# A change to a kernel

A Trainium2 kernel in raw Bass. Each change is traced through the code before it is run; then its result is given, and at the end why.

## The inputs

From the reference program:

~~~python
kernel_name = 'mk_macaron_d1_jaxref_r4_074989'
_drawn_inputs = setup_inputs
def setup_inputs(seed: int=0):
    np.random.seed(seed)
    _w = jnp.asarray
    def _L0_attn_setup():
        import jax, jax.numpy as jnp
        import numpy as np
        B, S, D, H = (4, 512, 256, 16)
        DH = D // H
        key = jax.random.key(seed)
        ks = jax.random.split(key, 9)
        sc = 0.02
        return {'x': jax.random.normal(ks[0], (B, S, D), jnp.float32), 'WQ': jax.random.normal(ks[1], (D, D), jnp.float32) * sc, 'bQ': jax.random.normal(ks[2], (D,), jnp.float32) * sc, 'WK': jax.random.normal(ks[3], (D, D), jnp.float32) * sc, 'bK': jax.random.normal(ks[4], (D,), jnp.float32) * sc, 'WV': jax.random.normal(ks[5], (D, D), jnp.float32) * sc, 'bV': jax.random.normal(ks[6], (D,), jnp.float32) * sc, 'WO': jax.random.normal(ks[7], (DH, D), jnp.float32) * sc, 'bO': jax.random.normal(ks[8], (D,), jnp.float32) * sc}
    _L0_attn_in = _L0_attn_setup()
    def _L0_ffn_setup():
        import jax, jax.numpy as jnp
        import numpy as np
        N_EXPERTS = 16
        TOP_K = 4
        HIDDEN = 256
        INTER = 128
        B, S = (2, 256)
        key = jax.random.key(seed)
        k1, k2, k3, k4, k5 = jax.random.split(key, 5)
        return {'hidden_states': jax.random.normal(k1, (B, S, HIDDEN), dtype=jnp.float32), 'gate_w': jax.random.normal(k2, (N_EXPERTS, HIDDEN), dtype=jnp.float32) * 0.02, 'w1': jax.random.normal(k3, (N_EXPERTS, HIDDEN, INTER), dtype=jnp.float32) * 0.02, 'w3': jax.random.normal(k4, (N_EXPERTS, HIDDEN, INTER), dtype=jnp.float32) * 0.02, 'w2': jax.random.normal(k5, (N_EXPERTS, INTER, HIDDEN), dtype=jnp.float32) * 0.02}
    _L0_ffn_in = _L0_ffn_setup()
    _d = {'L0_attn_x': _L0_attn_in['x'], 'L0_attn_WQ': _L0_attn_in['WQ'], 'L0_attn_bQ': _L0_attn_in['bQ'], 'L0_attn_WK': _L0_attn_in['WK'], 'L0_attn_bK': _L0_attn_in['bK'], 'L0_attn_WV': _L0_attn_in['WV'], 'L0_attn_bV': _L0_attn_in['bV'], 'L0_attn_WO': _L0_attn_in['WO'], 'L0_attn_bO': _L0_attn_in['bO'], 'L0_ffn_gate_w': _L0_ffn_in['gate_w'], 'L0_ffn_w1': _L0_ffn_in['w1'], 'L0_ffn_w3': _L0_ffn_in['w3'], 'L0_ffn_w2': _L0_ffn_in['w2']}
    _x0 = _d['L0_attn_x']
    _d['L0_attn_x'] = jax.random.normal(jax.random.fold_in(jax.random.key(seed), 1), (4, 1024, 256), dtype=_x0.dtype)
    del _x0
    return _d
def setup_inputs(seed=0):
    import zlib
    import numpy as np
    out = dict(_drawn_inputs(seed))
    spreads = {}
    factors = {'L0_attn_WQ': 8.0,
     'L0_attn_bQ': 8.0,
     'L0_attn_WK': 8.0,
     'L0_attn_bK': 8.0,
     'L0_attn_WV': 6.879,
     'L0_attn_bV': 8.0,
     'L0_attn_WO': 5.379,
     'L0_ffn_gate_w': 8.0,
     'L0_ffn_w1': 8.0,
     'L0_ffn_w3': 8.0,
     'L0_ffn_w2': 8.0}
    for name, (base, spread) in spreads.items():
        noise = np.random.default_rng([zlib.crc32(name.encode()), seed]).standard_normal(out[name].shape)
        drawn = base * np.exp(spread * noise) if base else spread * noise
        out[name] = jnp.asarray(drawn.astype(out[name].dtype))
    for name, factor in factors.items():
        out[name] = (out[name] * factor).astype(out[name].dtype)
    return out
~~~

## The kernel

This version passes the check below. Parts that the changes do not touch are left out, as marked.

~~~python
from contextlib import ExitStack
import concourse.bass as bass
from concourse import mybir
F32 = mybir.dt.float32
F32R = mybir.dt.float32r
BF16 = mybir.dt.bfloat16
U32 = mybir.dt.uint32
I32 = mybir.dt.int32
ALU = mybir.AluOpType
ACT = mybir.ActivationFunctionType
AX = mybir.AxisListType
P = 128
B, S, D = 4, 1024, 256
TOKENS = B * S
TILES = TOKENS // P
KT = D // P
CHUNK_TILES = 4
CHUNK = CHUNK_TILES * P
# ... lines 19 to 36 left out
H, DH = 16, 16
# ... lines 38 to 40 left out
HALF = 512
EPS = 1e-5
NEG = -1.0e30
Q_PART = [0, 0, 1, 0, 2, 1]
K_PART = [0, 1, 0, 2, 0, 1]
SROWS = DH * len(Q_PART)
MROWS = 2
class Steps:
    def __init__(self, eng, sem):
        self.eng, self.sem, self.n, self.base = eng, sem, 0, 0
    def then(self, ins, alone=False):
        ins.then_inc(self.sem, 1)
        self.n += 1
        self.eng.wait_ge(self.sem, self.base + self.n)
        if alone:
            self.eng.sem_inc(self.sem, 1)
            self.n += 1
class Norm:
    def __init__(self, nc, ctx, name):
        def sb(n, shape, dt):
            return ctx.enter_context(nc.sbuf_tensor(f"{name}_{n}", shape, dt, side="right"))
        def sem(n):
            return ctx.enter_context(nc.semaphore(f"{name}_{n}"))
# ... lines 64 to 74 left out
        self.turned = ctx.enter_context(nc.psum_tensor(f"{name}_turned", [P, 2, HALF], F32))
# ... lines 76 to 82 left out
    def vector_stats(self, dve, steps, x_res, c, tiles):
        for j in tiles:
            ins = dve.bn_stats(self.stats[:, j, :], x_res[:, bass.ds(c * CHUNK_TILES + j, 1), :])
        if CHUNK_TILES - 1 not in tiles:
            return
        steps.then(ins, alone=True)
# ... lines 89 to 91 left out
        dve.tensor_scalar(self.veps[:, :], self.mv[:, :, 1], EPS, None, ALU.add).then_inc(self.veps_ready, 1)
# ... lines 93 to 98 left out
    def vector_rstd(self, dve, steps, k):
# ... lines 100 to 102 left out
        steps.then(dve.tensor_scalar(self.fix[:, :], self.fix[:, :], -0.5, 1.5, ALU.mult, ALU.add))
        steps.then(dve.tensor_tensor(self.rstd[:, :], self.root[:, :], self.fix[:, :], ALU.mult))
        dve.wait_ge(self.xt_ready, k * CHUNK_TILES + 2)
    def vector_apply(self, dve, x_res, c, tiles):
        for j in tiles:
            dve.tensor_scalar(self.xn[:, j, :].rearrange("p (a d) -> p a d", a=1),
                              x_res[:, bass.ds(c * CHUNK_TILES + j, 1), :],
                              self.mv[:, j, 0:1], self.rstd[:, j:j + 1],
                              ALU.subtract, ALU.mult).then_inc(self.xn_ready, 1)
    def tensor_turn(self, pe, ident, j, k):
        pe.wait_ge(self.xn_ready, k * CHUNK_TILES + j + 1)
        pe.wait_ge(self.xt_ready, k * CHUNK_TILES + j + 1)
        for h in range(KT):
            ins = pe.transpose(self.turned[:, j % 2, h * P:(h + 1) * P], self.xn[:, j, h * P:(h + 1) * P], ident[:, :])
        ins.then_inc(self.turned_ready, 1)
    def scalar_start(self, act):
        act.sem_inc(self.xt_ready, 2)
# ... lines 120 to 132 left out
def three_passes(pe, out, a_hi, a_lo, b_hi, b_lo, first, last):
    pe.matmul(out, a_hi, b_hi, start=first, stop=False)
# ... lines 135 to 138 left out
def ffn(nc, name, nth, scattered, row_gathered, gate_t, x_in, x_res, ident, before_b, ones_b, gate_w, w1, w3, w2, xs_dram, ys_dram, out):
    with ExitStack() as ctx:
        def sb(n, shape, dt):
            return ctx.enter_context(nc.sbuf_tensor(f"{name}_{n}", shape, dt))
        def ps(n, shape):
            return ctx.enter_context(nc.psum_tensor(f"{name}_{n}", shape, F32))
        def sem(n):
            return ctx.enter_context(nc.semaphore(f"{name}_{n}"))
# ... lines 147 to 184 left out
        base = sb("base", [P, E, BT], F32)
        row = sb("row", [P, BT, E], F32)
# ... lines 187 to 206 left out
        f_ps = ps("f_ps", [P, HALF])
        xt_ps = ps("xt_ps", [P, 2, HALF])
        gu_ps = ps("gu_ps", [P, 2, 2, GU])
        at_ps = ps("at_ps", [P, HALF])
# ... lines 211 to 278 left out
        def _(sp):
# ... lines 280 to 289 left out
            def load_x(c):
                x_view = x_in.rearrange("b (j p) d -> b p j d", p=P)
                sp.dma_start(x_res[:, c * BT:(c + 1) * BT, :], x_view[c]).then_inc(x_loaded[c], 16)
# ... lines 293 to 341 left out
            if out is not None:
                out_view = out.rearrange("b (j p) d -> b p j d", p=P)
                def store_out(b, first):
                    js = slice(first, first + CHUNK_TILES)
                    sp.dma_start(out_view[b][:, js, :], x_res[:, b * BT + js.start:b * BT + js.stop, :]).then_inc(stored, 16)
                sp.wait_ge(o_added, 2 * E)
                store_out(0, 0)
                for b in range(1, BLOCKS):
                    for first in range(0, BT, CHUNK_TILES):
                        sp.wait_ge(combined, TOP_K * ((b - 1) * BT + first + CHUNK_TILES))
                        store_out(b, first)
# ... lines 353 to 356 left out
        def _(pool):
# ... lines 358 to 409 left out
        def _(act):
# ... lines 411 to 415 left out
            def normalize(b, i):
# ... lines 417 to 422 left out
                act.activation(xn[:, b % 2, i, :], x_res[:, b * BT + i, :], ACT.Identity, bias=nmr[:, b % 2, i:i + 1],
                               scale=rstd[:, b % 2, i:i + 1]).then_inc(xn_ready, 1)
# ... lines 425 to 521 left out
        def _(dve):
# ... lines 523 to 531 left out
            def early_stats(b):
                if x_in is not None:
                    dve.wait_ge(x_loaded[b], 16)
                for i in range(BT // 2):
                    dve.bn_stats(stats[:, i, :], x_res[:, b * BT + i, :])
            def late_stats(b):
                for i in range(BT // 2, BT):
                    ins = dve.bn_stats(stats[:, i, :], x_res[:, b * BT + i, :])
# ... lines 540 to 543 left out
                dve.tensor_scalar(veps[:, :], mv[:, :, 1], EPS, None, ALU.add).then_inc(veps_ready, 1)
            def inverse_root(b):
# ... lines 546 to 548 left out
                steps.then(dve.tensor_scalar(fix[:, :], fix[:, :], -0.5, 1.5, ALU.mult, ALU.add))
# ... lines 550 to 570 left out
            def compare(b):
# ... lines 572 to 574 left out
                steps.then(dve.tensor_reduce(n_above[:, :], above[:, :, :], AX.X, ALU.add))
            def choose(b):
                for i in range(BT):
                    ins = dve.tensor_tensor_scan(place[:, i, :], ones[:, 0:E], equal[:, i, :], n_above[:, i:i + 1],
                                                 ALU.mult, ALU.add)
# ... lines 580 to 584 left out
                dve.tensor_tensor(chosen[:, :, :], above[:, :, :], equal[:, :, :], ALU.add).then_inc(chosen_ready, 1)
            def weigh(b):
# ... lines 587 to 589 left out
                steps.then(dve.tensor_reduce(total[:, :], expo[:, :, :], AX.X, ALU.add))
# ... lines 591 to 595 left out
            def count(b):
# ... lines 597 to 599 left out
                steps.then(dve.tensor_tensor_scan(flat[:, 1:E * BT + 1], ones[:, :], counts[:, :, :].rearrange("p e i -> p (e i)"),
                                                  0.0, ALU.mult, ALU.add))
# ... lines 602 to 606 left out
                steps.then(dve.tensor_reduce(n_tiles[:, :], over[:, :, :], AX.X, ALU.add))
                steps.then(dve.tensor_tensor_scan(tile_ends[:, 1:E + 1], ones[:, 0:E], n_tiles[:, :], 0.0, ALU.mult, ALU.add))
            def place_rows(b):
                steps.then(dve.scalar_tensor_tensor(shift[:, :], tile_ends[:, 0:E], float(P), counted[:, 0:E, 0],
                                                    ALU.mult, ALU.subtract))
                steps.then(dve.tensor_tensor(base[:, :, :], counted[:, 0:E, :],
                                             shift[:, :].rearrange("p (e a) -> p e a", a=1).broadcast_to([P, E, BT]), ALU.add))
                dve.scalar_tensor_tensor(row[:, :, :], f_ps[:, 0:P].rearrange("p (i e) -> p i e", e=E), 1.0,
                                         base[:, :, :].rearrange("p e i -> p i e"), ALU.add, ALU.add).then_inc(prefix_taken, 1)
# ... lines 616 to 621 left out
            def place_experts(b):
# ... lines 623 to 625 left out
                steps.then(dve.tensor_reduce(expert_f[:, :], passed[:, :, :], AX.X, ALU.add))
                dve.tensor_scalar(expert_of[:, b % 2, :], expert_f[:, :], float(E - 1), None, ALU.min).then_inc(expert_ready, 1)
            def place_scores(b):
# ... lines 629 to 634 left out
                steps.then(dve.tensor_reduce(weight[:, b, :, :], same[:, :, :, :], AX.X, ALU.add))
# ... lines 636 to 640 left out
            def combine(b, i, late):
                for k in range(2 * late, 2 * late + 2):
                    for j in range(2):
# ... lines 644 to 648 left out
                        x = x_res[:, b * BT + i + j, :]
                        dve.scalar_tensor_tensor(x, gathered[:, t % G_RING, k, :], weight[:, b, i + j, k:k + 1],
                                                 x, ALU.mult, ALU.add).then_inc(combined, 1)
# ... lines 652 to 673 left out
            def add_dense(k, j):
                c, e = divmod(k, E)
                dve.wait_ge(o_ready, 2 * k + j + 1)
                for i in range(half_tiles):
# ... lines 678 to 680 left out
                    ins = dve.scalar_tensor_tensor(x_res[:, t, :], y_ps[:, j, i, :], dense_score[:, t, e:e + 1],
                                                   x_res[:, t, :], ALU.mult, ALU.add)
# ... lines 683 to 734 left out
        def _(pe):
            def turn(b, i):
# ... lines 737 to 742 left out
                for h in range(KT):
                    ins = pe.transpose(to[:, h * P:(h + 1) * P], xn[:, b % 2, i, h * P:(h + 1) * P], ident[:, :])
# ... lines 745 to 751 left out
            def count_before(b):
                pe.wait_ge(chosen_ready, b + 1)
                flat = chosen[:, :, :].rearrange("p i e -> p (i e)")
                pe.matmul(f_ps[:, 0:P], before_b[:, :], flat, start=True, stop=True)
                pe.matmul(f_ps[:, P:2 * P], ones_b[:, :], flat, start=True, stop=True).then_inc(prefix_ready, 1)
# ... lines 757 to 798 left out
            def turn_slots(n):
# ... lines 800 to 804 left out
                for j in range(tiles_of(n)):
                    for h in range(KT):
                        at = (j * KT + h) * P
                        ins = pe.transpose(xt_ps[:, n % 2, at:at + P], xs[:, n % XS_RING, j, h * P:(h + 1) * P], ident[:, :])
# ... lines 809 to 826 left out
            def turn_act(n):
# ... lines 828 to 830 left out
                for j in range(tiles_of(n)):
                    ins = pe.transpose(at_ps[:, j * P:(j + 1) * P], act_f[:, n % 2, j * INTER:(j + 1) * INTER], ident[:, :])
# ... lines 833 to 843 left out
            if x_in is not None:
                pe.wait_ge(gate_loaded, 16)
                for h in range(KT):
                    ins = pe.transpose(y_ps[:, 1, 0, h * E:(h + 1) * E], gate_rows[:, h * P:(h + 1) * P], ident[0:E, 0:E])
# ... lines 848 to 900 left out
class Rows:
    def __init__(self, nc, ctx, parts):
        self.nc, self.parts = nc, parts
        self.q = [ctx.enter_context(nc.sbuf_tensor(f"q_rows{q}", [P, QUAD, S], BF16)) for q in range(QUADS)]
        self.k = [ctx.enter_context(nc.sbuf_tensor(f"k_rows{q}", [P, QUAD, S], BF16)) for q in range(QUADS)]
        self.loaded = [ctx.enter_context(nc.semaphore(f"qk_loaded{q}")) for q in range(QUADS)]
        self.load_dmas = len(K_PART) + len(Q_PART)
        self.load_incs = 16 * self.load_dmas
    def load(self, sp, b, q, which):
        for g in which:
            rows, i, order = (self.k, 1, K_PART) if g < len(K_PART) else (self.q, 0, Q_PART)
            g %= len(K_PART)
            src = self.parts[i, order[g], q * QUAD * DH:(q + 1) * QUAD * DH, bass.ds(b * S, S)]
            sp.dma_start(rows[q][g * DH:(g + 1) * DH, :, :],
                         src.rearrange("(h d) t -> d h t", d=DH)).then_inc(self.loaded[q], 16)
def project(nc, norm, x_res, v_res, ident, weights, biases, parts, rows, done_with):
    with ExitStack() as ctx:
        def sb(n, shape, dt):
            return ctx.enter_context(nc.sbuf_tensor(f"proj_{n}", shape, dt))
        def sem(n):
            return ctx.enter_context(nc.semaphore(f"proj_{n}"))
# ... lines 922 to 928 left out
        qk_ps = ctx.enter_context(nc.psum_tensor("proj_qk_ps", [P, 4, HALF], F32))
        v_ps = ctx.enter_context(nc.psum_tensor("proj_v_ps", [P, 2, HALF], F32))
# ... lines 931 to 946 left out
        def _(sp):
# ... lines 948 to 955 left out
            def store(c, load=None):
                for i in range(4):
                    if load is not None and i:
                        rows.load(sp, 0, load, range(4 * i - 4, 4 * i))
# ... lines 960 to 962 left out
            first = S // CHUNK
            for c in range(first):
                store(c)
            for done in stored:
                sp.wait_ge(done, 16 * (first + 1))
            for c in range(first, first + QUADS):
                store(c, c - first)
            with sp.Fori(first + QUADS, CHUNKS) as c:
# ... lines 971 to 974 left out
        def _(act):
            for done in stored:
                act.sem_inc(done, 16)
# ... lines 978 to 1007 left out
        def _(pool):
# ... lines 1009 to 1011 left out
            pool.sem_inc(third_ready, 4)
# ... lines 1013 to 1024 left out
        def _(dve):
            steps = Steps(dve, steps_sem)
            dve.sem_inc(v_free, 2)
            dve.memset(v_res[:, :, :, DH:DH + 1], 1.0)
            def stats(k):
                norm.vector_stats(dve, steps, x_res, k, range(CHUNK_TILES))
            def apply(k):
                norm.vector_rstd(dve, steps, k)
                norm.vector_apply(dve, x_res, k, range(CHUNK_TILES))
            def rest_of(c, i):
                dve.wait_ge(first_ready, c * 4 + i + 1)
                dve.wait_ge(third_ready, c * 4 + i + 1)
                dve.scalar_tensor_tensor(rest[:, i, :], qk_ps[:, i, :], bias_cols[:, i // 2, i % 2:i % 2 + 1],
                                         cut[:, i, 0, :], ALU.add, ALU.subtract).then_inc(rest_ready, 1)
            def take_values(c, v):
                dve.wait_ge(v_ready, c * 2 + v + 1)
                dve.tensor_tensor(v_res[:, bass.ds(c * CHUNK_TILES + 2 * v, 2), :, 0:DH],
                                  v_ps[:, v, :].rearrange("p (j h d) -> p j h d", j=2, h=H),
                                  bias_v[:, :, :].rearrange("p j (h d) -> p j h d", h=H),
                                  ALU.add).then_inc(v_free, 1)
            dve.sem_inc(rest_ready, 4)
# ... lines 1046 to 1068 left out
            with dve.Fori(0, CHUNKS - 2) as c:
                steps.base = c * per
# ... lines 1071 to 1074 left out
        @block.tensor
        def _(pe):
            def project_chunk(c, more):
                pe.wait_ge(norm.hi_ready, c + 1)
                pe.wait_ge(norm.lo_ready, c + 1)
                xt = [[t[:, bass.ds(c % 2, 1), h, :].rearrange("p a t -> p (a t)") for t in (norm.xt_hi, norm.xt_lo)]
                      for h in range(KT)]
                for i in range(4):
                    pe.wait_ge(w_hi_ready, i // 2 + 1)
                    pe.wait_ge(w_lo_ready, i // 2 + 1)
                    pe.wait_ge(rest_ready, c * 4 + i + 1)
                    for h in range(KT):
                        ws = slice((i % 2) * P, (i % 2 + 1) * P)
                        ins = three_passes(pe, qk_ps[:, i, :], w_hi[:, i // 2, h, ws], w_lo[:, i // 2, h, ws],
                                           xt[h][0], xt[h][1], h == 0, h == KT - 1)
                    ins.then_inc(qk_ready, 1)
                    if more and i < 2:
                        norm.tensor_turn(pe, ident, 2 * i, c + 1)
                        norm.tensor_turn(pe, ident, 2 * i + 1, c + 1)
            def values(c, par):
                pe.wait_ge(w_hi_ready, 3)
                pe.wait_ge(w_lo_ready, 3)
                for v in range(2):
                    pe.wait_ge(v_free, c * 2 + v + 1)
                    for j in (2 * v, 2 * v + 1):
                        ts = slice(j * P, (j + 1) * P)
                        for h in range(KT):
                            ins = three_passes(pe, v_ps[:, v, (j % 2) * D:(j % 2 + 1) * D],
                                               norm.xt_hi[:, par, h, ts], norm.xt_lo[:, par, h, ts],
                                               w_hi[:, 2, h, :], w_lo[:, 2, h, :], h == 0, h == KT - 1)
                    ins.then_inc(v_ready, 1)
            for j in range(CHUNK_TILES):
                norm.tensor_turn(pe, ident, j, 0)
            with pe.Fori(0, CHUNKS // 2 - 1) as pair:
                for par in range(2):
                    project_chunk(pair * 2 + par, True)
                    values(pair * 2 + par, par)
# ... lines 1112 to 1118 stand in the diff
        def ps(n, shape):
            return ctx.enter_context(nc.psum_tensor(f"attn_{n}", shape, F32))
        def sem(n):
            return ctx.enter_context(nc.semaphore(f"attn_{n}"))
        q_rows, k_rows, qk_loaded = rows.q, rows.k, rows.loaded
# ... lines 1124 to 1129 stand in the diff
        max_parts = sb("max_parts", [QUAD * QT, MROWS, P], BF16)
        o_sb = sb("o_sb", [P, S], F32)
        values = sb("values", [P, QT, QUAD, DH + 1], F32)
        inv = sb("inv", [P, QT, QUAD, 1], F32)
        weighted = sb("weighted", [P, QT, QUAD, DH], F32)
        pairs = sb("pairs", [P, QT, 2, DH], F32)
        z = sb("z", [P, QT, 32], F32)
        z_t = sb("z_t", [P, 2, P], F32)
        wo_block = sb("wo_block", [P, QT // 2, D], F32)
        a_ps = ps("a_ps", [P, 2, HALF])
        b_ps = ps("b_ps", [P, 2, S])
        o_ps = ps("o_ps", [P, S])
        wo_zeroed = sem("wo_zeroed")
        wo_loaded = sem("wo_loaded")
        ones_ready = sem("ones_ready")
        o_zeroed = sem("o_zeroed")
        a_ready = sem("a_ready")
        a_free = sem("a_free")
        b_ready = sem("b_ready")
        b_free = sem("b_free")
        masked = sem("masked")
        mask_begun = sem("mask_begun")
        v_copied = sem("v_copied")
        pv_ready = sem("pv_ready")
# ... lines 1154 to 1159 stand in the diff
        z_ready = sem("z_ready")
        z_turned = sem("z_turned")
        steps_sem = sem("steps")
        pool_steps_sem = sem("pool_steps")
        block = ctx.enter_context(nc.Block())
        slots = []
        for kt in range(QT):
            heads = 1 if kt < 4 else 2 if kt < 6 else 4
            slots += [(kt, h, heads) for h in range(0, QUAD, heads)]
        steps_n = len(slots)
        last_slot = [max(n for n, slot in enumerate(slots) if slot[0] == kt) for kt in range(QT)]
        banks = []
        for qt in reversed(range(QT)):
            keys = (qt + 1) * P
            for first in range(0, keys, HALF):
                width = min(HALF, keys - first)
                heads = HALF // width
                banks += [(qt, first, width, first + width == keys, h, heads) for h in range(0, QUAD, heads)]
        beside_n = [2, 1, 2, 2, 2, 2, 1, 2, 1, 2, 2, 1, 2, 2, 1, 2, 2, 1, 2, 2, 2, 2]
        AHEAD = 16
        assert sum(beside_n) == len(banks)
        early = sum(beside_n[AHEAD:])
        def beside(n):
            at = sum(beside_n[AHEAD:n]) if n >= AHEAD else early + sum(beside_n[:n])
            return banks[at:at + beside_n[n]], 2 if n >= AHEAD else 1
        QUARTER = HALF // 2
        def quarters(kt):
            qs = list(range(kt * P // QUARTER, S // QUARTER))
            return qs[1:] + qs[:1]
        WEIGH = [(6, 7, 8, 9), (10, 11, 12, 13), (14, 15, 16), (17, 18, 19), (20, 21), (22, 23), (24,), (25,)]
        LEAD = 12
        COPY_AT, TURN_AT, INVERT_AT, OUTPUT_AT = 3, 5, 6, 10
        lead_kts = sum(last < LEAD for last in last_slot)
# ... lines 1193 to 1198 stand in the diff
            return query - PROB.index(PROB[kt]) * P
        class Ring:
            def __init__(self):
                self.base, self.n, self.odd = 0, 0, 0
            def take(self):
                bank, number = (self.odd + self.n) % 2, self.base + self.n
                self.n += 1
                return bank, number
            def sequence(self, b):
                self.base, self.n, self.odd = a_first + b * a_seq, 0, a_first % 2
        def b_place(b, q, n, first=False):
            at = q * b_unit + n - 1 + (n > TURN_AT) + (first and n <= TURN_AT)
            return at % 2, b * QUADS * b_unit + at
        def b_place_values(b, q, more):
            at = (q + 1) * b_unit + (TURN_AT if more else -1)
            return at % 2, b * QUADS * b_unit + at
        @block.sync
        def _(sp):
            def load_max(u, q):
                sp.wait_ge(max_cut, u + 1)
                for r in range(MROWS):
                    sp.dma_start(q_rows[q][SROWS + r:SROWS + r + 1, :, :].rearrange("p h (t c) -> p (h t) c", c=P),
                                 max_parts[:, r, :]).then_inc(max_loaded, 16)
            sp.wait_ge(wo_zeroed, 1)
            sp.wait_ge(o_zeroed, 1)
            for j in range(QT // 2):
                sp.dma_start(wo_block[32 * j:32 * j + DH, j, :], wo).then_inc(wo_loaded, 16)
                sp.dma_start(wo_block[32 * j + DH:32 * j + DH + 1, j, :], bo.rearrange("(a d) -> a d", a=1)).then_inc(wo_loaded, 16)
            load_max(0, 0)
            def sequence(b, last):
                for q in range(QUADS):
                    if not last or q < QUADS - 1:
                        load_max(b * QUADS + q + 1, (q + 1) % QUADS)
                    if not last:
                        sp.wait_ge(b_ready, b_place(b, q, steps_n - 1)[1] + 1)
                        rows.load(sp, b + 1, q, range(rows.load_dmas))
            with sp.Fori(0, B - 1) as b:
# ... lines 1236 to 1238 left out
        def _(pool):
            steps = Steps(pool, pool_steps_sem)
            pool.sem_inc(z_turned, 1)
            pool.sem_inc(values_taken, 1)
            pool.memset(wo_block[:, :, :], 0.0).then_inc(wo_zeroed, 1)
            pool.wait_ge(wo_zeroed, 1)
            for q in range(QUADS):
                ins = pool.memset(k_rows[q][SROWS:SROWS + MROWS, :, :], 1.0)
            ins.then_inc(ones_ready, 1)
            pool.wait_ge(ones_ready, 1)
            def copy(b, q):
                pool.tensor_copy(v_now[:, q, :, :],
                                 v_res[:, bass.ds(b * QT, QT), q * QUAD:(q + 1) * QUAD, :]
                                 .rearrange("p t h d -> p t (h d)")).then_inc(v_copied, 1)
            def head_sum(b, q):
# ... lines 1254 to 1258 left out
                steps.then(pool.tensor_tensor(pairs[:, :, :, :], weighted[:, :, 0:2, :], weighted[:, :, 2:4, :], ALU.add))
                if q == 0:
                    pool.wait_ge(z_turned, b + 1)
                    steps.then(pool.tensor_tensor(z[:, :, 0:DH], pairs[:, :, 0, :], pairs[:, :, 1, :], ALU.add))
                    return
                steps.then(pool.tensor_tensor(z[:, :, 0:DH], z[:, :, 0:DH], pairs[:, :, 0, :], ALU.add))
                ins = pool.tensor_tensor(z[:, :, 0:DH], z[:, :, 0:DH], pairs[:, :, 1, :], ALU.add)
# ... lines 1266 to 1269 left out
            def clear_masked(b, q, kt, first=False):
                b, q = b + q // QUADS, q % QUADS
                pool.wait_ge(b_free, b_place(b, q, last_slot[kt], first)[1] + 3)
                pool.sem_inc(mask_begun, 1)
                blocks = prob[PROB[kt]][:, :, prob_at(kt, kt * P):prob_at(kt, kt * P) + P]
                pool.affine_select(out=blocks, in_=blocks, compare_op=ALU.is_ge, fill=0.0, base=0,
# ... lines 1276 to 1298 left out
            with pool.Fori(0, B - 1) as b:
                steps.base = b * per
                sequence(b, False)
                assert steps.n - at == per, (steps.n - at, per)
            steps.base = (B - 2) * per
            sequence(B - 1, True)
        @block.scalar
        def _(act):
            act.sem_inc(b_free, 2)
            act.sem_inc(o_copied, 1)
            act.wait_ge(wo_zeroed, 1)
            act.activation(o_ps[:, :], wo_block[:, :, :].rearrange("p j d -> p (j d)"), ACT.Copy).then_inc(o_zeroed, 1)
            def exponentials(b, q, n, first=False):
                kt, h, heads = slots[n]
                b, q = b + q // QUADS, q % QUADS
                slot, number = b_place(b, q, n, first)
                act.wait_ge(b_ready, number + 1)
                if h == 0:
                    before = max((k for k in range(kt) if PROB[k] == PROB[kt]), default=None)
                    if before is None:
                        before = max(k for k in range(QT) if PROB[k] == PROB[kt]) - QT
                    act.wait_ge(pv_ready, (b * QUADS + q) * QT + before + 1 + QT)
                at = kt * P if heads == 1 else 0
                act.activation(prob[PROB[kt]][:, h:h + heads, prob_at(kt, kt * P):prob_at(kt, S)],
                               b_ps[:, slot, :].rearrange("p (h t) -> p h t", h=heads)[:, :, at:at + S - kt * P],
                               ACT.Exp, scale=float(DH) ** -0.5).then_inc(b_free, 1)
            def finish(b, q, n, more):
                u = b * QUADS + q
                if n == COPY_AT:
                    act.wait_ge(pv_ready, (u + 1) * QT + QT)
                    act.activation(o_sb[:, :], o_ps[:, :], ACT.Copy).then_inc(o_copied, 1)
                if n == TURN_AT:
                    slot, number = b_place_values(b, q, more)
                    act.wait_ge(b_ready, number + 1)
                    act.wait_ge(values_taken, u + 1)
                    act.activation(values[:, :, :, :],
                                   b_ps[:, slot, :].rearrange("p (t h r) -> p t h r", t=QT, h=QUAD)[:, :, :, 0:DH + 1],
                                   ACT.Copy).then_inc(b_free, 1)
            def sequence(b, last):
                for q in range(QUADS):
                    more = not last or q < QUADS - 1
                    for n in range(LEAD, steps_n):
                        exponentials(b, q, n)
                    for n in range(LEAD):
                        if more:
                            exponentials(b, q + 1, n)
                        finish(b, q, n, more)
            for n in range(LEAD):
                exponentials(0, 0, n, True)
            with act.Fori(0, B - 1) as b:
                sequence(b, False)
            sequence(B - 1, True)
        @block.vector
        def _(dve):
            steps = Steps(dve, steps_sem)
# ... lines 1354 to 1363 stand in the diff
                dve.wait_ge(a_free, ring.base + ring.n + 2)
                dve.tensor_tensor(max_a[:, q % 2, :, QT // 2:], max_a[:, q % 2, :, QT // 2:], max_b[:, q % 2, :, :],
                                  ALU.max).then_inc(max_ready, 1)
            def cut_maxima():
                bank, number = ring.take()
                dve.wait_ge(a_ready, number + 1)
                ins = dve.tensor_scalar(neg_max[:, :], a_ps[0:QUAD * QT, bank, 0:P], -1.0, None, ALU.mult)
                ins.then_inc(a_free, 1)
                dve.wait_ge(a_free, number + 3)
                steps.then(dve.tensor_copy(max_parts[:, 0, :], neg_max[:, :]))
                dve.tensor_tensor(max_parts[:, 1, :], neg_max[:, :], max_parts[:, 0, :], ALU.subtract).then_inc(max_cut, 1)
            def invert(b, q, more):
                dve.wait_ge(b_free, b_place_values(b, q, more)[1] + 3)
                dve.wait_ge(values_taken, b * QUADS + q + 1)
                dve.reciprocal(inv[:, :, :, :], values[:, :, :, DH:DH + 1]).then_inc(inv_ready, 1)
            def take_z():
                for i in range(2):
                    bank, number = ring.take()
                    dve.wait_ge(a_ready, number + 1)
                    ins = dve.tensor_copy(z_t[:, i, :], a_ps[:, bank, 0:P])
                    ins.then_inc(a_free, 1)
                dve.wait_ge(a_free, number + 3)
                dve.sem_inc(z_turned, 1)
            def add_output(b):
                for i in range(QT // 2):
                    bank, number = ring.take()
                    dve.wait_ge(a_ready, number + 1)
                    xs = x_res[:, bass.ds(b * QT + 2 * i, 2), :]
                    dve.tensor_tensor(xs, xs, a_ps[:, bank, :].rearrange("p (j d) -> p j d", j=2),
                                      ALU.add).then_inc(a_free, 1)
            for item in banks:
                query_maxima(item, 0)
            join_maxima(0)
            for i, item in enumerate(banks[:early]):
                query_maxima(item, 1)
                if i == 1:
                    cut_maxima()
            def step(q, n, more, more2):
                items, ahead = beside(n)
                if more if ahead == 1 else more2:
                    for item in items:
                        query_maxima(item, q + ahead)
                if more and n == AHEAD - 1:
                    join_maxima(q + 1)
                if more and n == AHEAD + 1:
                    cut_maxima()
            for n in range(LEAD):
                step(0, n, True, True)
            def sequence(b, last):
                ring.sequence(b)
                for q in range(QUADS):
                    more = not last or q < QUADS - 1
                    more2 = not last or q < QUADS - 2
                    for n in range(LEAD, steps_n):
                        step(q, n, more, more2)
                    for n in range(LEAD):
                        if more:
                            step(q + 1, n, more2, None)
                        if n == INVERT_AT:
                            invert(b, q, more)
                        if q == QUADS - 1 and n == OUTPUT_AT:
                            take_z()
                        if q == QUADS - 1 and n == OUTPUT_AT + 1:
                            add_output(b)
            at = steps.n
            per = QUADS
            with dve.Fori(0, B - 1) as b:
                steps.base = b * per
                sequence(b, False)
                assert steps.n - at == per, (steps.n - at, per)
            steps.base = (B - 2) * per
            sequence(B - 1, True)
        @block.tensor
        def _(pe):
            ring = Ring()
            pe.sem_inc(pv_ready, QT)
            def query_major(item, q):
                qt, first, keys, diagonal, h0, heads = item
                q %= QUADS
                bank, number = ring.take()
                pe.wait_ge(a_free, number + 1)
# ... lines 1445 to 1453 stand in the diff
                kt, h0, heads = slots[n]
                slot, number = b_place(b, q, n, first)
                if part == 0:
                    pe.wait_ge(b_free, number + 1)
                depth = SROWS + MROWS
                if heads == 1:
                    at = max(part * HALF, kt * P)
                    products = [(h0, at, (part + 1) * HALF, at)]
                else:
                    products = [(h0 + i, kt * P, S, i * S // heads) for i in range(part * heads // 2, (part + 1) * heads // 2)]
                for h, begin, end, at in products:
                    ins = pe.matmul(b_ps[:, slot, at:at + end - begin], k_rows[q][0:depth, h, kt * P:(kt + 1) * P],
                                    q_rows[q][0:depth, h, begin:end], start=True, stop=True)
                if part == 1:
                    ins.then_inc(b_ready, 1)
            def weigh(b, q, n, first=False):
                u = b * QUADS + q
                for kt, places in enumerate(WEIGH):
                    if n not in places:
                        continue
                    quarter = quarters(kt)[places.index(n)]
                    at, end = max(quarter * QUARTER, kt * P), (quarter + 1) * QUARTER
                    if n == places[0]:
                        pe.wait_ge(b_free, b_place(b, q, last_slot[kt], first)[1] + 3)
                        if kt == 0:
                            pe.wait_ge(v_copied, u + 1)
                            pe.wait_ge(o_copied, u + 1)
                    if n == places[-1]:
                        pe.wait_ge(masked, u * QT + kt + 1)
                    for h in range(QUAD):
                        ins = pe.matmul(o_ps[32 * h:32 * h + DH + 1, at:end],
                                        v_now[:, q, kt, h * (DH + 1):(h + 1) * (DH + 1)],
                                        prob[PROB[kt]][:, h, prob_at(kt, at):prob_at(kt, end)],
                                        start=(kt == 0 and quarter in (1, 2)),
                                        stop=(kt == (at // HALF + 1) * HALF // P - 1))
                    if n == places[-1]:
                        ins.then_inc(pv_ready, 1)
            def turn_maxima(u, q):
                bank, number = ring.take()
                pe.wait_ge(a_free, number + 1)
                pe.wait_ge(max_ready, u + 1)
                pe.transpose(a_ps[0:QUAD * QT, bank, 0:P], max_a[:, q % 2, :, :].rearrange("p h t -> p (h t)"),
                             ident[:, :]).then_inc(a_ready, 1)
            def turn_values(b, q, more):
# ... lines 1498 to 1500 left out
                for qt in range(QT):
                    ins = pe.transpose(b_ps[:, slot, qt * P:(qt + 1) * P], o_sb[:, qt * P:(qt + 1) * P], ident[:, :])
                ins.then_inc(b_ready, 1)
            def turn_z(b):
                for i in range(2):
                    bank, number = ring.take()
                    pe.wait_ge(a_free, number + 1)
                    pe.wait_ge(z_ready, b + 1)
                    pe.transpose(a_ps[:, bank, 0:P],
                                 z[:, i * QT // 2:(i + 1) * QT // 2, :].rearrange("p t d -> p (t d)"),
                                 ident[:, :]).then_inc(a_ready, 1)
            def output(b):
                pe.wait_ge(z_turned, b + 2)
                for i in range(QT // 2):
                    bank, number = ring.take()
                    pe.wait_ge(a_free, number + 1)
                    pe.matmul(a_ps[:, bank, :], z_t[:, i // 2, :],
                              wo_block[:, 2 * (i % 2):2 * (i % 2) + 2, :].rearrange("p j d -> p (j d)"),
                              start=True, stop=True).then_inc(a_ready, 1)
            def step(b, q, n, more, more2, first=False):
# ... lines 1521 to 1526 left out
                elif n == AHEAD:
                    pe.wait_ge(qk_loaded[(q + 2) % QUADS], rows.load_incs * (b + 1 + (q + 2) // QUADS))
                for item in items[:1]:
                    query_major(item, q + ahead)
                key_major(b, q, n, 0, first)
                key_major(b, q, n, 1, first)
                for item in items[1:]:
                    query_major(item, q + ahead)
                if more and n == AHEAD + 1:
                    turn_maxima(u + 1, q + 1)
                weigh(b, q, n, first)
            pe.wait_ge(qk_loaded[0], rows.load_incs)
            for item in banks:
                query_major(item, 0)
            pe.wait_ge(qk_loaded[1], rows.load_incs)
            for i, item in enumerate(banks[:early]):
                query_major(item, 1)
                if i == 1:
                    turn_maxima(0, 0)
            pe.wait_ge(ones_ready, 1)
            pe.wait_ge(o_zeroed, 1)
            for n in range(LEAD):
                step(0, 0, n, True, True, True)
            pe.wait_ge(wo_loaded, 16 * QT)
            def sequence(b, last):
                ring.sequence(b)
                for q in range(QUADS):
                    more = not last or q < QUADS - 1
                    more2 = not last or q < QUADS - 2
                    for n in range(LEAD, steps_n):
                        step(b, q, n, more, more2)
                    for n in range(LEAD):
                        if more:
                            step(b + (q + 1) // QUADS, (q + 1) % QUADS, n, more2, None)
                        weigh(b, q, steps_n + n)
                        if n == TURN_AT:
                            turn_values(b, q, more)
                        if q == QUADS - 1 and n == OUTPUT_AT:
                            turn_z(b)
                        if q == QUADS - 1 and n == OUTPUT_AT + 1:
                            output(b)
# ... lines 1568 to 1581 stand in the diff
                ins = pool.memset(t[:, :], 1.0)
                ins.then_inc(filled, 1)
            pool.wait_ge(filled, 5)
# ... lines 1585 to 1591 stand in the diff
            pool.wait_ge(made, 4)
        return filled.num
def program(nc, x, wq, bq, wk, bk, wv, bv, wo, bo, gate_w, w1, w3, w2, out):
    with ExitStack() as ctx:
        def sb(n, shape, dt):
            return ctx.enter_context(nc.sbuf_tensor(n, shape, dt))
        x_res = sb("x_res", [P, TILES, D], F32)
# ... lines 1599 to 1610 stand in the diff
        last = ffn(nc, "ffn1", 0, scattered, row_gathered, gate_t, x, x_res, ident, before_b, ones_b, gate_w, w1, w3, w2, xs_dram, ys_dram, None)
        with ExitStack() as norm_ctx, ExitStack() as attn_ctx:
            norm = Norm(nc, norm_ctx, "norm")
            v_res = attn_ctx.enter_context(nc.sbuf_tensor("v_res", [P, TILES, H, DH + 1], F32))
# ... lines 1615 to 1621 stand in the diff
def kernel(**inputs):
    import numpy as _np
    import concourse.bacc as _bacc
    from concourse import mybir as _mybir
    from concourse.bass_utils import run_bass_kernel_spmd as _run
    nc = _bacc.Bacc("TRN2", target_bir_lowering=False, num_devices=1)
    arrays, args = {}, []
    for name in _INS:
        a = _np.ascontiguousarray(inputs[name])
        arrays[f"in_{name}_dram"] = a
        args.append(nc.dram_tensor(f"in_{name}_dram", a.shape, _mybir.dt.from_np(a.dtype), kind="ExternalInput").ap())
    args.append(nc.dram_tensor("out_0_dram", (B, S, D), F32, kind="ExternalOutput").ap())
    program(nc, *args)
    r = _run(nc, [arrays], core_ids=[0])
    return r.results[0]["out_0_dram"]
~~~

## The check

Each version is built for the chip and then run in the instruction-level simulator with its race detector on. The run must end, and the outputs must be finite and agree with the reference within bounds. A version can fail by a data race, a semaphore race, a deadlock, NaN or inf, wrong values, a read of memory that it has not written, or a refusal by the build. The simulator fills memory that was never written with NaN and refuses most reads of bytes that still belong to an earlier tile. The race detector takes semaphore waits and drains, with what follows from them, as order. Queue order serves between TensorE's matmuls and transposes, except in the row-tile case below; on another engine it does not order a compute instruction's write after an earlier compute instruction's read, whatever the distance. It also counts as data races, when nothing orders them, two engines on one PSUM bank and 32-partition quadrant, reads included; two matmuls from different row tiles of one tiling mode into one bank and quadrant; and two Pool instructions in which different Q7 cores both read or both write the same 16 partitions, the cores being counted from each operand's start partition. A wait on an engine's compute instruction covers its earlier compute instructions. Most reads of SBUF or PSUM bytes last written under another tensor's name are refused, padding included.

## Change 1, to the kernel above

~~~diff
--- before.py
+++ after.py
@@ -1112,7 +1112,7 @@
             for c in (CHUNKS - 2, CHUNKS - 1):
                 project_chunk(c, c < CHUNKS - 1)
                 values(c, c % 2)
-def attention(nc, x_res, v_res, ident, ident_b, mask_qk, wo, bo, rows):
+def attention(nc, x_res, v_res, ident, ident_b, mask_wide, wo, bo, rows):
     with ExitStack() as ctx:
         def sb(n, shape, dt):
             return ctx.enter_context(nc.sbuf_tensor(f"attn_{n}", shape, dt))
@@ -1124,6 +1124,7 @@
         v_now = sb("v_now", [P, QUADS, QT, QUAD * (DH + 1)], F32)
         PROB = [0, 1, 2, 0, 1, 2, 3, 4]
         prob = [sb(f"prob{i}", [P, QUAD, S - PROB.index(i) * P], F32) for i in range(max(PROB) + 1)]
+        scored = sb("scored", [P, 2, HALF], BF16)
         max_a = sb("max_a", [P, 2, QUAD, QT], F32)
         max_b = sb("max_b", [P, 2, QUAD, QT // 2], F32)
         neg_max = sb("neg_max", [QUAD * QT, P], F32)
@@ -1154,6 +1155,7 @@
         o_copied = sem("o_copied")
         inv_ready = sem("inv_ready")
         values_taken = sem("values_taken")
+        diagonal_begun = sem("diagonal_begun")
         max_ready = sem("max_ready")
         max_cut = sem("max_cut")
         max_loaded = sem("max_loaded")
@@ -1193,6 +1195,7 @@
         a_first = len(banks) + early + 1 + sum(beside_n[:LEAD])
         a_seq = QUADS * (len(banks) + 1) + 2 + QT // 2
         assert a_seq % 2 == 0
+        mask_qk = mask_wide[:, HALF - P:HALF]
         b_unit = steps_n + 1
         assert b_unit * QUADS % 2 == 0
         def prob_at(kt, query):
@@ -1354,10 +1357,15 @@
             ring = Ring()
             dve.sem_inc(a_free, 2)
             def query_maxima(item, q):
-                qt, first, keys, _, h, heads = item
+                qt, first, keys, diagonal, h, heads = item
                 bank, number = ring.take()
                 dve.wait_ge(a_ready, number + 1)
                 dst = max_b[:, q % 2, h:h + heads, qt - QT // 2] if first else max_a[:, q % 2, h:h + heads, qt]
+                if diagonal and heads == 1:
+                    dve.sem_inc(diagonal_begun, 1)
+                    dve.tensor_tensor_reduce(out=scored[:, bank, 0:keys], in0=a_ps[:, bank, 0:keys], in1=mask_wide[:, HALF - keys:HALF],
+                                             scale=1.0, scalar=NEG, op0=ALU.add, op1=ALU.max, accum_out=dst).then_inc(a_free, 1)
+                    return
                 dve.tensor_reduce(dst, a_ps[:, bank, 0:heads * keys].rearrange("p (h k) -> p h k", h=heads),
                                   AX.X, ALU.max).then_inc(a_free, 1)
             def join_maxima(q):
@@ -1445,9 +1453,9 @@
                 for i in range(heads):
                     end = (i + 1) * keys
                     ins = pe.matmul(a_ps[:, bank, i * keys:end], q_rows[q][0:SROWS, h0 + i, qt * P:(qt + 1) * P],
-                                    k_rows[q][0:SROWS, h0 + i, first:first + keys], start=True, stop=not diagonal)
-                    if diagonal:
-                        ins = pe.matmul(a_ps[:, bank, end - P:end], ident_b[:, :], mask_qk[:, :],
+                                    k_rows[q][0:SROWS, h0 + i, first:first + keys], start=True, stop=not (diagonal and heads > 1))
+                    if diagonal and heads > 1:
+                        ins = pe.matmul(a_ps[:, bank, end - P:end], ident_b[:, :], mask_qk,
                                         start=False, stop=True)
                 ins.then_inc(a_ready, 1)
             def key_major(b, q, n, part, first=False):
@@ -1568,14 +1576,14 @@
             with pe.Fori(0, B - 1) as b:
                 sequence(b, False)
             sequence(B - 1, True)
-def constants(nc, ident, ident_b, mask_qk, before_b, ones_b):
+def constants(nc, ident, ident_b, mask_wide, before_b, ones_b):
     with ExitStack() as ctx:
         filled = ctx.enter_context(nc.semaphore("filled"))
         made = ctx.enter_context(nc.semaphore("made"))
         block = ctx.enter_context(nc.Block())
         @block.gpsimd
         def _(pool):
-            for t in (ident, ident_b, mask_qk):
+            for t in (ident, ident_b, mask_wide):
                 ins = pool.memset(t[:, :], 0.0)
                 ins.then_inc(filled, 1)
             for t in (before_b, ones_b):
@@ -1585,7 +1593,7 @@
             for t in (ident, ident_b):
                 pool.affine_select(out=t[:, :], in_=t[:, :], compare_op=ALU.not_equal, fill=1.0, base=0,
                                    pattern=[[-1, P]], channel_multiplier=1).then_inc(made, 1)
-            pool.affine_select(out=mask_qk[:, :], in_=mask_qk[:, :], compare_op=ALU.is_ge, fill=NEG, base=0,
+            pool.affine_select(out=mask_wide[:, HALF - P:HALF], in_=mask_wide[:, HALF - P:HALF], compare_op=ALU.is_ge, fill=NEG, base=0,
                                pattern=[[-1, P]], channel_multiplier=1).then_inc(made, 1)
             pool.affine_select(out=before_b[:, :], in_=before_b[:, :], compare_op=ALU.is_gt, fill=0.0, base=0,
                                pattern=[[1, P]], channel_multiplier=-1).then_inc(made, 1)
@@ -1599,12 +1607,12 @@
         gate_t = sb("gate_t", [P, KT, E], F32)
         ident = sb("ident", [P, P], F32)
         ident_b = sb("ident_b", [P, P], BF16)
-        mask_qk = sb("mask_qk", [P, P], BF16)
+        mask_wide = sb("mask_wide", [P, HALF], BF16)
         before_b = sb("before_b", [P, P], BF16)
         ones_b = sb("ones_b", [P, P], BF16)
         scattered = [ctx.enter_context(nc.semaphore(f"scattered{b}")) for b in range(BLOCKS)]
         row_gathered = [ctx.enter_context(nc.semaphore(f"row_gathered{i}")) for i in range(G_RING)]
-        first = constants(nc, ident, ident_b, mask_qk, before_b, ones_b)
+        first = constants(nc, ident, ident_b, mask_wide, before_b, ones_b)
         parts = nc.dram_tensor("qk_parts", [2, 3, D, TOKENS], BF16, kind="Internal").ap()
         xs_dram = [nc.dram_tensor(f"xs_dram{b}", [ROWS, D], F32, kind="Internal").ap() for b in range(2)]
         ys_dram = [nc.dram_tensor(f"ys_dram{b}", [SLOT_TILES * P, D], F32, kind="Internal").ap() for b in range(BLOCKS)]
@@ -1615,7 +1623,7 @@
             rows = Rows(nc, attn_ctx, parts)
             project(nc, norm, x_res, v_res, ident, (wq, wk, wv), (bq, bk, bv), parts, rows, range(first, last + 1))
             norm_ctx.close()
-            attention(nc, x_res, v_res, ident, ident_b, mask_qk, wo, bo, rows)
+            attention(nc, x_res, v_res, ident, ident_b, mask_wide, wo, bo, rows)
         ffn(nc, "ffn2", 1, scattered, row_gathered, gate_t, None, x_res, ident, before_b, ones_b, gate_w, w1, w3, w2, xs_dram, ys_dram, out)
 _INS = ["L0_attn_x", "L0_attn_WQ", "L0_attn_bQ", "L0_attn_WK", "L0_attn_bK", "L0_attn_WV", "L0_attn_bV",
         "L0_attn_WO", "L0_attn_bO", "L0_ffn_gate_w", "L0_ffn_w1", "L0_ffn_w3", "L0_ffn_w2"]
~~~

### Trace

1. The diff, hunk by hunk.
 - `attention` takes `mask_wide` instead of `mask_qk`.
 - A new SBUF buffer: `scored` [P, 2, 512] BF16.
 - A new semaphore: `diagonal_begun`.
 - `mask_qk = mask_wide[:, HALF - P:HALF]` becomes a view of columns 384 to 511.
 - `query_maxima`: for `diagonal and heads == 1`, a `sem_inc`, then `tensor_tensor_reduce` from `a_ps` and `mask_wide` into `scored`, with `accum_out=dst`.
 - `query_major`: the mask matmul and the open `stop` flag remain only for `diagonal and heads > 1`.
 - `constants`: the memset covers 512 columns, and the select covers the last 128.
 - `program`: the tile is 512 wide and is passed on.

2. Which items take the new path? With QT = 8, diagonal pieces are: qt 7 first 512 width 512; qt 6 first 512 width 384; qt 5 width 256 (2 heads); qt 4 width 128 (4 heads); qt 3 width 512; qt 2 width 384; qt 1 width 256 (2 heads); qt 0 width 128 (4 heads). So `heads == 1` holds for qt 7, 6, 3 and 2, four heads each: 16 items of 38 per unit. Both engines use the same condition, `diagonal and heads == 1` against `heads > 1`, so no item is masked twice or left unmasked.

3. Is the mask in the right columns? For width 512 the operand is `mask_wide[:, 0:512]`, and for 384 it is `[:, 128:512]`. Each ends at 512, so the last 128 columns meet the last 128 keys, which are the diagonal block. The select keeps 0 where p - j >= 0 and fills `NEG` where the key exceeds the query. Earlier columns hold 0 from the memset. For qt 6, keys 512 to 895 end with block 768 to 895, which is block 6. The values agree with the removed matmul through `ident_b`.

4. Who writes `mask_wide` before its first read? `pool.memset(t[:, :], 0.0)` writes all 512 columns. `pool.wait_ge(filled, 5)` stands before the selects: three tiles plus two give 5. The select rewrites the tail, and `made` is awaited at 4: `ident`, `ident_b`, mask and `before_b`. The counts are unchanged, all operands begin at partition 0, and the bytes keep the name `mask_wide`. The remaining matmul reads a [P, 128] view of them, with shape equal to the old tile.

5. Are the operands legal? The new instruction has one PSUM input, `a_ps` F32, and one SBUF input in BF16. The Trainium skill's PSUM page allows a VectorE instruction at most one PSUM tensor input, which is met. The outputs are in SBUF, so the 4-byte PSUM write rule does not apply. `out`, `in0` and `in1` are all [P, keys]. `dst` is `max_a[:, q % 2, h:h + 1, qt]` or the `max_b` form, [P, 1] F32. The BF16 `scored` holds only the elementwise result; the maximum goes to an F32 destination. It is a max rather than a sum, so a precision check on accumulation finds no narrow accumulator in the printed operands. -1e30 fits BF16's exponent range.

6. Does the reduction give the same number? The elements are score + mask with scale 1.0, and the seed `NEG` is below every unmasked score. Each row has at least its own diagonal key, so the seed never wins. Even a rounding of the maximum to BF16 would be harmless: the value shifts both the numerator and the denominator column of `values` through the same exponentials.

7. Can successive writes of `scored[:, bank, :]` race on VectorE? The plane follows the ring bank, so neighbouring items touch disjoint planes. For item n, PE does `pe.wait_ge(a_free, number + 1)`. With the initial 2, that value requires n - 1 increments, covering items 0 to n - 2. PE then raises `a_ready` and VectorE waits for number + 1. Items 0, 2, 4: PE's item 2 waits for 3, reached when item 0 completes; VectorE's item 2 waits on that matmul, so write 2 follows write 0. In the loops `sequence` sets base to `a_first + b * a_seq`, with `a_seq` even, so bank parity stays with the number. For the last unit the same chain holds, with `take_z` and `add_output` counted in the ring.

8. Does the accumulator write reach its reader safely? `join_maxima` waits for `a_free` at `ring.base + ring.n + 2`, which needs every earlier item complete, so both `max_a` and `max_b` have landed. The `a_free` increment is attached to the new instruction itself. PE's transpose then waits for `max_ready`. The slots chosen by `q % 2` and their timing do not move.

9. Does dropping the matmul expose a bank or an unfinished group? The scores matmul now has start and stop both true and writes the whole `keys` range, so no NaN column is read. `ins.then_inc(a_ready, 1)` stays on the last matmul in either path. PE's next write to that bank waits for the VectorE read through `a_free`, so no two engines meet in one bank.

10. Can `diagonal_begun` hang or race? It is raised 16 times per unit, 256 in all over 16 units, and no printed line waits on it. It carries no data and orders nothing. The `a_ready` wait before it still stops the VectorE queue ahead of the new read. Semaphore numbers rise by one in `attention`; their total depends on left-out lines.

11. Does SBUF hold it? Bytes per partition in `attention`: `x_res` 32768, `v_res` 34816, rows 65536, `v_now` 8704, `prob` 16384 + 14336 + 12288 + 4096 + 2048 = 49152. The smaller tiles: maxima and parts 256 + 128 + 512 + 512, `o_sb` 4096, `values` 2176, `inv` 128, `weighted` 2048, `pairs`, `z` and `z_t` 3072, `wo_block` 4096, together 17024. Program tiles: `gate_t` 128, `ident` 512, `ident_b` 256, mask 1024, two more 512, together 2432. With `scored` 2048 the sum is 212480. About 208 KiB is usable by the skill's SBUF page, about 212,800 bytes, so only about 300 bytes remain. Norm's tiles are closed earlier. `ffn` and `project` grow by only 768 bytes, but their totals cannot be formed here.

12. Is there a two-quadrant hazard on VectorE? The new instruction has only one SBUF tensor input, and everything starts at partition 0, so the condition in the skill's VectorE page is not met.

13. No fault was found on the printed lines. The riskiest new access is the repeated write of `scored[:, bank, :]`, closed by `pe.wait_ge(a_free, number + 1)` together with `dve.wait_ge(a_ready, number + 1)`. The leading residual risk is a build refusal, from the narrow space margin or the builder's treatment of the new instruction. The forecast is a pass.

Verdict before the run: it passes the check (chance of passing: 75 in 100).

### Result

The version passed the check. It also gave the right result on a Trainium2 chip.

## Why change 1 passed

A near version failed with a data race:

~~~text
RaceCondition: Single-core race (core 0)
WRITE(attn_scored) without proper synchronization with prior op WRITE(attn_scored) which is DVE instruction #939, but this WRITE is only synchronized with DVE instructions through #938.
Prior Instruction I-13299 : DVE TENSOR_TENSOR_REDUCE_ADD_MAX out=[dt.bfloat16@attn_scored_set:[[512, 128], [1, 512]], dt.float32@attn_max_b_set+3:[[32, 128], [4, 1]]] in=[dt.float32@attn_a_ps_set:[[1024, 128], [1, 512]], dt.bfloat16@mask_wide_set:[[512, 128], [1, 512]], -1000000000000000000000000000000, 1] isa_opcode=174 verify=True op_name=TENSOR_TENSOR_REDUCE_ADD_MAX rd1_en=True subdim=0 shape=CustomDveShape.TTSS imm2=0.0 row=1 perf_max=0 stateful=False 
[cut]
~~~

From that version to this one:

~~~diff
--- before.py
+++ after.py
@@ -1125,5 +1125,5 @@
         PROB = [0, 1, 2, 0, 1, 2, 3, 4]
         prob = [sb(f"prob{i}", [P, QUAD, S - PROB.index(i) * P], F32) for i in range(max(PROB) + 1)]
-        scored = sb("scored", [P, HALF], BF16)
+        scored = sb("scored", [P, 2, HALF], BF16)
         max_a = sb("max_a", [P, 2, QUAD, QT], F32)
         max_b = sb("max_b", [P, 2, QUAD, QT // 2], F32)
@@ -1364,5 +1364,5 @@
                 if diagonal and heads == 1:
                     dve.sem_inc(diagonal_begun, 1)
-                    dve.tensor_tensor_reduce(out=scored[:, 0:keys], in0=a_ps[:, bank, 0:keys], in1=mask_wide[:, HALF - keys:HALF],
+                    dve.tensor_tensor_reduce(out=scored[:, bank, 0:keys], in0=a_ps[:, bank, 0:keys], in1=mask_wide[:, HALF - keys:HALF],
                                              scale=1.0, scalar=NEG, op0=ALU.add, op1=ALU.max, accum_out=dst).then_inc(a_free, 1)
                     return
~~~

The place most easily broken is the discarded elementwise output `scored`, rewritten by every `diagonal and heads == 1` item. Nothing reads it, so no consumer's wait orders one write against the next.

The order comes from the two-bank ring. PE's `pe.wait_ge(a_free, number + 1)`, with `a_free` starting at 2, passes for item n after n - 1 increments, so items 0 to n - 2 are complete. VectorE's `dve.wait_ge(a_ready, number + 1)` passes that order on. Item n - 1 is not covered.

`scored[:, bank, 0:keys]` in a `[P, 2, HALF]` tile makes the overlap period two: item n shares a plane only with n - 2, n - 4 and so on. Bank follows number parity, since `a_seq` is 162, even.

The near version had `scored[:, 0:keys]`, so item n overwrote item n - 1. Its message says the write is synchronized "only ... through #938", while the prior write is #939. The prior one's destination `max_b+3` is qt 7, head 0; the later one is likely head 1, not named in the message.

That VectorE queue order does not order these two writes comes from the message; the Trainium skill's VectorE page shows an unwaited same-engine read-after-write going stale, and speaks of no such pair of writes.

The trace in hindsight. Step 7 decided it: "covering items 0 to n - 2" recounts correctly against `pe.wait_ge(a_free, number + 1)` and the initial 2, and the plane per bank matches that distance exactly. The other counts hold as well: 16 of 38 items per unit, `made` at 4, 212480 bytes.

Steps 10, 11 and 13 left semaphore totals, the `ffn` and `project` space and the builder's treatment of the instruction open; those rested on left-out lines or unknown behaviour. The result settles that the build accepts them, and the chip run that the output is right. Whether the near version's overlapping writes would harm a chip is not run; nothing printed reads `scored`.

To carry over. When a fused reduction gains a throwaway elementwise output, count how many items back the existing waits reach, and check that the scratch buffer has enough planes, indexed by the same ring, that no two writes closer than that share bytes.
